# A change to a kernel

A Trainium2 kernel in raw Bass. Each change is traced through the code before it is run; then its result is given, and at the end why.

## The inputs

From the reference program:

~~~python
kernel_name = 'mk_adj_preln_d1_adj_r2_a1190a'
_drawn_inputs = setup_inputs
def setup_inputs(seed: int=0):
    np.random.seed(seed)
    _w = jnp.asarray
    def _rec_inputs():
        import jax
        import jax.numpy as jnp
        _gk = jax.random.key(seed)
        x = -0.0005207 + 1.001 * jax.random.normal(jax.random.fold_in(_gk, 1), (4096, 128), jnp.float32)
        _a = jax.random.bernoulli(jax.random.fold_in(_gk, 2), 0.00195312, (4096, 4096))
        _a = jnp.logical_or(_a, jnp.eye(4096, dtype=bool))
        _af = _a.astype(jnp.float32)
        _af = _af * jax.random.uniform(jax.random.fold_in(_gk, 3), (4096, 4096), jnp.float32, 0.05, 1)
        adj = _af
        return (x, adj)
    x, adj = _rec_inputs()
    def _L0_gnn_setup():
        import jax, jax.numpy as jnp
        import numpy as np
        D_IN = 128
        D_ATTN = 64
        STEPS = 2
        TOP_P = 0.9
        TAU = 1.0
        LN_EPS = 1e-05
        N_NODES = 4096
        def _top_p_attention(X, W1, W2, W3):
            q = X @ W1.T @ W2.T
            k = X @ W3.T
            logits = q @ k.T / TAU
            probs = jax.nn.softmax(logits, axis=-1)
            idx = jnp.argsort(-probs, axis=-1)
            sp = jnp.take_along_axis(probs, idx, axis=-1)
            cs = jnp.cumsum(sp, axis=-1)
            keep_sorted = cs - sp < TOP_P
            rows = jnp.arange(probs.shape[0])[:, None]
            mask = jnp.zeros(probs.shape, dtype=bool).at[rows, idx].set(keep_sorted)
            A = probs * mask
            return A / jnp.maximum(A.sum(-1, keepdims=True), 1e-12)
        key = jax.random.key(seed)
        ks = jax.random.split(key, 8)
        N, d, da, steps = (N_NODES, D_IN, D_ATTN, STEPS)
        X = jax.random.normal(ks[0], (N, d), dtype=jnp.float32)
        S = jax.random.uniform(ks[1], (N, N), dtype=jnp.float32)
        W1 = jax.random.normal(ks[2], (da, d), dtype=jnp.float32) / np.sqrt(d)
        W2 = jax.random.normal(ks[3], (da, da), dtype=jnp.float32) / np.sqrt(da)
        W3 = jax.random.normal(ks[4], (da, d), dtype=jnp.float32) / np.sqrt(d)
        U1 = jax.random.normal(ks[5], (steps, d, d), dtype=jnp.float32) / np.sqrt(d)
        U2 = jax.random.normal(ks[6], (steps, d, d), dtype=jnp.float32) / np.sqrt(d)
        ln_g = jnp.ones((d,), dtype=jnp.float32)
        ln_b = jnp.zeros((d,), dtype=jnp.float32)
        return {'X': X, 'S': S, 'W1': W1, 'W2': W2, 'W3': W3, 'U1': U1, 'U2': U2, 'ln_g': ln_g, 'ln_b': ln_b}
    _L0_gnn_all = _L0_gnn_setup()
    _L0_gnn_in = {k: v for k, v in _L0_gnn_all.items() if k in ('W1', 'W2', 'W3', 'U1', 'U2', 'ln_g', 'ln_b')}
    del _L0_gnn_all
    return {'x': x, 'adj': adj, 'L0_gnn_W1': _L0_gnn_in['W1'], 'L0_gnn_W2': _L0_gnn_in['W2'], 'L0_gnn_W3': _L0_gnn_in['W3'], 'L0_gnn_U1': _L0_gnn_in['U1'], 'L0_gnn_U2': _L0_gnn_in['U2'], 'L0_gnn_ln_g': _L0_gnn_in['ln_g'], 'L0_gnn_ln_b': _L0_gnn_in['ln_b']}
def setup_inputs(seed=0):
    import zlib
    import numpy as np
    out = dict(_drawn_inputs(seed))
    spreads = {'L0_gnn_ln_g': (1.0, 0.2), 'L0_gnn_ln_b': (0.0, 0.1)}
    factors = {}
    for name, (base, spread) in spreads.items():
        noise = np.random.default_rng([zlib.crc32(name.encode()), seed]).standard_normal(out[name].shape)
        drawn = base * np.exp(spread * noise) if base else spread * noise
        out[name] = jnp.asarray(drawn.astype(out[name].dtype))
    for name, factor in factors.items():
        out[name] = (out[name] * factor).astype(out[name].dtype)
    return out
~~~

## The kernel

This version passes the check below. Parts that the changes do not touch are left out, as marked.

~~~python
import math
from contextlib import ExitStack
import concourse.bass as bass
from concourse import mybir
F32 = mybir.dt.float32
BF16 = mybir.dt.bfloat16
I32 = mybir.dt.int32
U8 = mybir.dt.uint8
ALU = mybir.AluOpType
ACT = mybir.ActivationFunctionType
AX = mybir.AxisListType
P = 128
STEPS = 2
TOP_P = 0.9
LN_EPS = 1e-5
BANK = 512
BISECTIONS = 42
ROUND = 4e-6
EVALS = (1, 2)
GUESS = ((-14.8658, -0.6017, -0.04, -0.0704, 1.6025),
         (-12.0063, -0.1983, 0.487, -0.7893, 1.3023))
SAMPLE = 1024
AHEAD = (18.0, 17.0)
AHEAD_AGAIN = 14.0
SHRINK = 5.0
FEW = 30.0
PIECES = 16
ROUNDS = 6
def program(nc, x, adj, adj_t, w1, w2_t, w3_t, u1_t, u2_t, ln_g, ln_b, eye, out):
    N, D = x.shape
    DA = w1.shape[0]
    NT = N // P
    LN2 = math.log(2.0)
    LOG_NODES = math.log(N / math.sqrt(2 * math.pi))
    PAIRS = NT // 2
    CHUNK = 2 * BANK
    BUFS = 4
    NC = N // CHUNK
    NB = N // BANK
    JC = 4
    AB = 4
    AC = NT // JC
    FILLS = NT * NB + 2 * PAIRS
    xa_dram = nc.dram_tensor("xa_next", [N, D], F32, kind="Internal").ap()
    xf_dram = nc.dram_tensor("xf_next", [N, D], F32, kind="Internal").ap()
    z_dram = nc.dram_tensor("z_sum", [N, D], F32, kind="Internal").ap()
    def tiled(ap):
        return ap.rearrange("(t p) d -> p t d", p=P)
    with ExitStack() as ctx:
        def sb(name, shape, dt=F32):
            return ctx.enter_context(nc.sbuf_tensor(name, shape, dt))
        def sem(name):
            return ctx.enter_context(nc.semaphore(name))
        ps_logits = ctx.enter_context(nc.psum_tensor("ps_logits", [P, 2, CHUNK], F32))
        ps_turn = ctx.enter_context(nc.psum_tensor("ps_turn", [P, 2, BANK], F32))
        ps_att = ctx.enter_context(nc.psum_tensor("ps_att", [P, BANK], F32))
        ps_adj = ctx.enter_context(nc.psum_tensor("ps_adj", [P, BANK], F32))
        xa = sb("xa", [P, NT, D])
        xf = sb("xf", [P, NT, D])
        bufs = sb("bufs", [P, BUFS, N])
        probs_t = sb("probs_t", [P, NT, 2 * P])
        q_ab = sb("q_ab", [P, N], BF16)
        q_ac = sb("q_ac", [P, N], BF16)
        k_ab = sb("k_ab", [P, N], BF16)
        k_ba = sb("k_ba", [P, N], BF16)
        k_ca = sb("k_ca", [P, N], BF16)
        adj_buf = sb("adj_buf", [P, AB, JC, 2 * P])
        att_t = sb("att_t", [P, 2 * P])
        adj_out_t = sb("adj_out_t", [P, 2 * P])
        fin = sb("fin", [P, 2, 2, 2 * D])
        z_base = fin[:, 0, :, D:2 * D]
        z_pair = sb("z_pair", [P, 2, D])
        eye_sb = sb("eye_sb", [P, P])
        ones = sb("ones", [P, 1])
        zeros = sb("zeros", [P, 1])
        wq2 = sb("wq2", [D, 2, DA])
        wk2 = sb("wk2", [D, 2, DA])
        u_eye = sb("u_eye", [D, 2, 2 * D])
        u_last = sb("u_last", [D, 2, D])
        row_inv = sb("row_inv", [P, NT])
        kept_inv = sb("kept_inv", [P, NT])
        kept = sb("kept", [P, NT])
        chunk_max = sb("chunk_max", [P, NC])
        neg_max = sb("neg_max", [P, BUFS])
        stat = sb("stat", [P, 6, NT])
        s = sb("s", [P, 12])
        tests = sb("tests", [P, 12])
        flags = sb("flags", [P, 4])
        below = sb("below", [P, N])
        unused = sb("unused", [P, N], U8)
        w1_sb = below[0:DA, 0:D]
        w2t_sb = below[0:DA, D:D + DA]
        MOST = NT - 2
        z_most = bufs[:, 0, 0:MOST * D].rearrange("p (t d) -> p t d", d=D)
        adj_rows = xf[:].rearrange("p t d -> p (t d)")
        squares = bufs[:, 1, :].rearrange("p (t d) -> p t d", d=D)
        gain = q_ab[:, 0:2 * D].bitcast(F32)
        shift = q_ab[:, 2 * D:4 * D].bitcast(F32)
        small = sb("small", [P, 8 * PIECES])
        window = sb("window", [P, 8 * ROUNDS])
        window_sum = sb("window_sum", [P, 1 + 8 * ROUNDS])
        window_tmp = sb("window_tmp", [P, 8 * ROUNDS])
        bad = sb("bad", [P, 32])
        bad_t = sb("bad_t", [P, 32])
        bad_any = sb("bad_any", [P, 8])
        raw = sb("raw", [P, BUFS, 4])
        half_mass = sb("half_mass", [P, BUFS, 2])
        mass_of = sb("mass_of", [P, BUFS])
        expo = sb("expo", [P, BUFS, 4])
        point = sb("point", [P, BUFS, 4])
        top_of = sb("top_of", [P, BUFS])
        g = sb("g", [P, BUFS, 20])
        row_tmp = sb("row_tmp", [P, 2])
        row_sum = sb("row_sum", [P, NT])
        minus_one = sb("minus_one", [P, 1])
        halves = sb("halves", [P, 1])
        def build_tile(tile, tiles=2):
            return probs_t[:, tile:tile + tiles, :].rearrange("p a b -> p (a b)")
        x_t = [build_tile(2 * i) for i in range(2)]
        rest = [[build_tile(4 + 4 * i + 2 * w) for w in range(2)] for i in range(2)]
        part = [[[build_tile(12 + 6 * i + 3 * w + m, 1).bitcast(BF16) for m in range(3)] for w in range(2)]
                for i in range(2)]
        loaded_x = sem("loaded_x")
        loaded_w = sem("loaded_w")
        normed = sem("normed")
        squared = sem("squared")
        consts = sem("consts")
        wq_ready = sem("wq_ready")
        w_ready = sem("w_ready")
        xt_ready = sem("xt_ready")
        xt_copied = sem("xt_copied")
        qk_ready = sem("qk_ready")
        part1_ready = sem("part1_ready")
        part1_sub = sem("part1_sub")
        qk_split = sem("qk_split")
        part3_ready = sem("part3_ready")
        k_ba_placed = sem("k_ba_placed")
        k_ca_placed = sem("k_ca_placed")
        logits_ready = sem("logits_ready")
        logits_taken = sem("logits_taken")
        max_ready = sem("max_ready")
        exp_ready = sem("exp_ready")
        masked = sem("masked")
        kept_ready = sem("kept_ready")
        stats_ready = sem("stats_ready")
        guess_ready = sem("guess_ready")
        point_ready = sem("point_ready")
# ... lines 148 to 150 left out
        turn_full = sem("turn_full")
        turn_free = sem("turn_free")
        att_done = sem("att_done")
        att_copied = sem("att_copied")
        adj_done = sem("adj_done")
        adj_copied = sem("adj_copied")
        adj_loaded = [sem(f"adj_loaded{c}") for c in range(AB)]
        adj_used = sem("adj_used")
# ... lines 159 to 176 left out
        norm_parts = ((z_most, MOST, slice(0, MOST)), (z_pair[:], NT - MOST, slice(MOST, NT)))
        block = ctx.enter_context(nc.Block())
        def fill_of_turn(step, t):
            return FILLS * step + NB * t + 2 * max(0, (t - 1) // 2)
        def fill_of_finish(step, p):
            return fill_of_turn(step, min(2 * p + 2, NT - 1)) + NB
# ... lines 183 to 186 left out
        def moves(step, t):
            return EVALS[0] * t if step == 0 else EVALS[0] * NT + EVALS[1] * t
        def evals(step, t):
            return 2 * moves(step, t)
        STORES = 3
        def stored_before(step, p):
            return 16 * (STORES * p if step == 0 else STORES * PAIRS + p)
        @block.sync
        def _(sp):
# ... lines 196 to 205 left out
            def load_adj(step, p, chunks):
                n = AC * (PAIRS * step + p)
                for c in chunks:
                    src = adj_t[c * JC * P:(c + 1) * JC * P, bass.ts(p, 2 * P)].rearrange("(j q) i -> q j i", q=P)
                    if n + c >= AB:
                        sp.wait_ge(adj_used, n - AB + c + 1)
                    sp.dma_start(adj_buf[:, c % AB], src).then_inc(adj_loaded[c % AB], 16)
            def rows(ap, p):
                return tiled(ap)[:, bass.ts(p, 2), :]
            def store(step, p):
                sp.wait_ge(z_ready, PAIRS * step + p + 1)
                sp.dma_start(rows(z_dram, p), z_pair[:]).then_inc(stored, 16)
                if step == 0:
                    sp.dma_start(rows(xa_dram, p), fin[:, 0, :, D:2 * D]).then_inc(stored, 16)
                    sp.dma_start(rows(xf_dram, p), fin[:, 1, :, D:2 * D]).then_inc(stored, 16)
            def load_base(p):
                if p > 0:
                    sp.wait_ge(z_ready, PAIRS + p)
                sp.dma_start(z_base, rows(z_dram, p)).then_inc(z_base_loaded, 16)
            for step in range(STEPS):
                if step == 0:
                    load_adj(0, 0, range(AB))
                for p in range(PAIRS):
                    load_adj(step, p, range(AB, AC))
                    if p < PAIRS - 1:
                        load_adj(step, p + 1, range(AB))
                    if p > 0:
                        store(step, p - 1)
                    if step == 1:
                        load_base(p)
                if step == 0:
                    load_adj(1, 0, range(AB))
                    sp.wait_ge(stored, stored_before(0, PAIRS - 1))
                    sp.wait_ge(rows_summed, NT)
                    sp.dma_start(xf[:, 0:MOST, :], tiled(xf_dram)[:, 0:MOST, :]).then_inc(xf_most_loaded, 16)
                    sp.wait_ge(att_done, PAIRS)
                    sp.dma_start(xa[:, 0:MOST, :], tiled(xa_dram)[:, 0:MOST, :]).then_inc(xa_most_loaded, 16)
                    store(0, PAIRS - 1)
                    sp.wait_ge(stored, stored_before(1, 0))
                    sp.dma_start(xa[:, MOST:NT, :], tiled(xa_dram)[:, MOST:NT, :]).then_inc(xa_last_loaded, 16)
                    sp.dma_start(xf[:, MOST:NT, :], tiled(xf_dram)[:, MOST:NT, :]).then_inc(xf_last_loaded, 16)
            sp.wait_ge(adj_done, STEPS * PAIRS)
            sp.dma_start(xf[:], tiled(x)).then_inc(final_loaded, 16)
            sp.wait_ge(logits_ready, STEPS * NT * NC)
            sp.dma_start(gain, ln_g.unsqueeze(0).to_broadcast([P, D])).then_inc(final_loaded, 16)
            sp.dma_start(shift, ln_b.unsqueeze(0).to_broadcast([P, D])).then_inc(final_loaded, 16)
            sp.wait_ge(turn_full, fill_of_turn(1, NT - BUFS) + NB)
            sp.wait_ge(stored, stored_before(1, PAIRS - 1))
            sp.dma_start(z_most, tiled(z_dram)[:, 0:MOST, :]).then_inc(final_loaded, 16)
            for half, tiles in enumerate((slice(0, MOST), slice(MOST, NT))):
                sp.wait_ge(final_ready, half + 1)
                sp.dma_start(tiled(out)[:, tiles, :], xf[:, tiles, :]).then_inc(out_stored, 16)
            sp.wait_ge(out_stored, 32)
        @block.tensor
        def _(pe):
            pe.wait_ge(loaded_w, 16 * 11)
            for half in range(2):
                mm = pe.matmul(ps_att[:, half * DA:(half + 1) * DA], w1_sb, w2t_sb, start=True, stop=True)
            mm.then_inc(wq_ready, 1)
            def build_qk(step):
                for g in range(NB):
                    n = NB * step + g
                    if step == 0 and g == 0:
                        pe.wait_ge(normed, 1)
                        pe.wait_ge(w_ready, 1)
                    if step == 1 and g == 0:
                        pe.wait_ge(xa_most_loaded, 16)
                        pe.wait_ge(turn_free, FILLS)
                    if step == 1 and g == NB - 1:
                        pe.wait_ge(xa_last_loaded, 16)
                    turn_x(step, g)
                    if g > 0:
                        product(n - 1)
                product(NB * step + NB - 1)
            def turn_x(step, g):
                n = NB * step + g
                if n >= 2:
                    pe.wait_ge(xt_copied, n - 1)
                for j in range(BANK // P):
                    mm = pe.transpose(ps_turn[:, g % 2, j * P:(j + 1) * P], xa[:, 4 * g + j, :], eye_sb[:])
                mm.then_inc(xt_ready, 1)
            def product(n):
                pe.wait_ge(xt_copied, n + 1)
                if n >= 2:
                    pe.wait_ge(part1_sub, 2 * (n - 1))
                for w, weight in enumerate((wq2, wk2)):
                    mm = pe.matmul(ps_logits[:, n % 2, w * BANK:(w + 1) * BANK], weight[:].rearrange("p a b -> p (a b)"),
                                   x_t[n % 2], start=True, stop=True)
                mm.then_inc(qk_ready, 1)
            def logits_of(step, t, chunks=range(NC)):
                for c in chunks:
                    n = NC * NT * step + NC * t + c
                    if n >= 2:
                        pe.wait_ge(logits_taken, n - 1)
                    for b in range(2):
                        dst = ps_logits[:, c % 2, b * BANK:(b + 1) * BANK]
                        cols = slice((2 * c + b) * BANK, (2 * c + b + 1) * BANK)
                        for m, (q, k) in enumerate(((q_ab, k_ab), (q_ab, k_ba), (q_ac, k_ca))):
                            mm = pe.matmul(dst, q[:, bass.ts(t, P)], k[:, cols], start=(m == 0), stop=(m == 2))
                    mm.then_inc(logits_ready, 1)
            def turn(step, t):
                base = fill_of_turn(step, t)
                buf = t % BUFS
                pe.wait_ge(masked, NT * step + t + 1)
                for f in range(NB):
                    if base + f >= 2:
                        pe.wait_ge(turn_free, base + f - 1)
                    for j in range(BANK // P):
                        blk = BANK // P * f + j
                        mm = pe.transpose(ps_turn[:, f % 2, j * P:(j + 1) * P], bufs[:, buf, blk * P:(blk + 1) * P],
                                          eye_sb[:])
                    mm.then_inc(turn_full, 1)
            def att_product(step, p, tiles):
                if 0 in tiles:
                    pe.wait_ge(turn_free, fill_of_turn(step, 2 * p + 1) + NB)
                    if PAIRS * step + p > 0:
                        pe.wait_ge(att_copied, PAIRS * step + p)
                for j in tiles:
                    mm = pe.matmul(ps_att[:, 0:2 * P], xa[:, j, :], probs_t[:, j, :], start=(j == 0), stop=(j == NT - 1))
                if NT - 1 in tiles:
                    mm.then_inc(att_done, 1)
            def adj_product(step, p, chunks):
                n = PAIRS * step + p
                xf_in = xa if step == 0 else xf
                for c in chunks:
                    if c == 0 and n > 0:
                        pe.wait_ge(adj_copied, n)
                    pe.wait_ge(adj_loaded[c % AB], (n * (AC // AB) + c // AB + 1) * 16)
                    for j in range(JC):
                        mm = pe.matmul(ps_adj[:, 0:2 * P], xf_in[:, JC * c + j, :], adj_buf[:, c % AB, j, :],
                                       start=(c == 0 and j == 0), stop=False, skip_group_check=True)
                    mm.then_inc(adj_used, 1)
                if AC - 1 not in chunks:
                    return
                for tile in range(2):
                    mm = pe.matmul(ps_adj[:, tile * P:(tile + 1) * P], xf_in[:, 2 * p + tile, :], eye_sb[:], start=False,
                                   stop=(tile == 1), skip_group_check=True)
                mm.then_inc(adj_done, 1)
            def finish(step, p):
                n = PAIRS * step + p
                base = fill_of_finish(step, p)
                width = 2 * D if step == 0 else D
                for b, (src, ready) in enumerate(((att_t, att_copied), (adj_out_t, adj_copied))):
                    pe.wait_ge(ready, n + 1)
                    pe.wait_ge(turn_free, base + b - 1)
                    for tile in range(2):
                        mm = pe.matmul(ps_turn[:, b, tile * 2 * D:tile * 2 * D + width], src[:, tile * P:(tile + 1) * P],
                                       (u_eye if step == 0 else u_last)[:, b, :], start=True, stop=True)
                    mm.then_inc(turn_full, 1)
            for step in range(STEPS):
                build_qk(step)
                pe.wait_ge(qk_split, NB * (step + 1))
                pe.wait_ge(k_ca_placed, NB * (step + 1))
                pe.wait_ge(k_ba_placed, NB * (step + 1))
                for t in range(3):
                    logits_of(step, t)
                if step == 1:
                    pe.wait_ge(xf_most_loaded, 16)
                    pe.wait_ge(xf_last_loaded, 16)
                for t in range(NT + 1):
                    p, odd = t // 2, t % 2
                    ahead = t + 3 < NT
                    if t > 0:
                        turn(step, t - 1)
                    if ahead:
                        logits_of(step, t + 3, range(0, 2))
                    if odd:
                        adj_product(step, p, range(0, AC // 2))
                    elif p > 0:
                        att_product(step, p - 1, range(0, NT // 2))
                    if ahead:
                        logits_of(step, t + 3, range(2, NC))
                    if odd:
                        adj_product(step, p, range(AC // 2, AC))
                        if p > 0:
                            finish(step, p - 1)
                    elif p > 0:
                        att_product(step, p - 1, range(NT // 2, NT))
                finish(step, PAIRS - 1)
        @block.scalar
        def _(act):
            def load_rows(t):
                if t > 0:
                    act.wait_ge(rows_summed, t)
                act.dma_start(adj_rows, adj[t * P:(t + 1) * P, :]).then_inc(rows_loaded, 16)
            def sum_rows(t):
                act.wait_ge(rows_loaded, 16 * (t + 1))
                act.activation(adj_rows, adj_rows, ACT.Copy, accum_out=row_sum[:, t:t + 1]).then_inc(rows_summed, 1)
            load_rows(0)
            act.wait_ge(squared, 1)
            act.activation(bufs[:, 0, :], xa[:].rearrange("p t d -> p (t d)"), ACT.Square).then_inc(squared, 1)
            act.wait_ge(squared, 3)
            act.activation(stat[:, 3, :], stat[:, 2, :], ACT.Sqrt).then_inc(squared, 1)
            act.wait_ge(wq_ready, 1)
            act.activation(wq2[:].rearrange("p a b -> p (a b)"), ps_att[:, 0:2 * DA], ACT.Copy).then_inc(w_ready, 1)
            def build_qk(step):
                first, end = NB * step, NB * (step + 1)
                lo, hi = slice(0, DA), slice(DA, 2 * DA)
                take_x(first)
                for n in range(first, end):
                    if n + 1 < end:
                        take_x(n + 1)
                    i = n % 2
                    act.wait_ge(qk_ready, n + 1)
                    if n >= 2:
                        act.wait_ge(qk_split, n - 1)
                        act.wait_ge(k_ca_placed, n - 1)
                        act.wait_ge(k_ba_placed, n - 1)
                    for w in range(2):
                        act.activation(part[i][w][0], ps_logits[:, i, w * BANK:(w + 1) * BANK], ACT.Copy)\
                            .then_inc(part1_ready, 1)
                    for w in range(2):
                        act.wait_ge(part1_sub, 2 * n + w + 1)
                        act.activation(part[i][w][1], rest[i][w], ACT.Copy).then_inc(part1_ready, 1)
                    act.wait_ge(part1_ready, 4 * n + 4)
                    cols = slice((n - first) * BANK, (n - first + 1) * BANK)
                    act.activation(k_ba[lo, cols], part[i][1][1][lo, :], ACT.Copy)
                    act.activation(k_ba[hi, cols], part[i][1][0][hi, :], ACT.Copy).then_inc(k_ba_placed, 1)
            def take_x(n):
                act.wait_ge(xt_ready, n + 1)
                if n >= 2:
                    act.wait_ge(qk_ready, n - 1)
                act.activation(x_t[n % 2], ps_turn[:, n % 2, :], ACT.Copy).then_inc(xt_copied, 1)
            def sample(step, t):
                n, buf = NT * step + t, t % BUFS
                sampled = unused[:, 0:SAMPLE]
                act.wait_ge(max_ready, n + 1)
                if step == 0 and t >= 1:
                    act.wait_ge(eval_ready, evals(step, t))
                if step == 1:
                    act.wait_ge(eval_ready, evals(step, max(t - 1, 0)) + (2 if t > 0 else 0))
                act.activation(sampled, bufs[:, buf, 0:SAMPLE], ACT.Copy, accum_out=raw[:, buf, 0:1])\
                    .then_inc(stats_ready, 1)
                act.wait_ge(stats_ready, 2 * n + 1)
                act.activation(sampled, bufs[:, buf, 0:SAMPLE], ACT.Square, bias=neg_max[:, buf:buf + 1],
                               accum_out=raw[:, buf, 1:2]).then_inc(stats_ready, 1)
                act.wait_ge(stats_ready, 2 * n + 2)
            def exp_of(step, t):
                buf = t % BUFS
                for half in range(2):
                    cols = slice(half * (N // 2), (half + 1) * (N // 2))
                    act.activation(bufs[:, buf, cols], bufs[:, buf, cols], ACT.Exp, bias=neg_max[:, buf:buf + 1],
                                   accum_out=half_mass[:, buf, half:half + 1]).then_inc(exp_ready, 1)
            def measure(step, t, m):
                n, buf = moves(step, t) + m, t % BUFS
                act.wait_ge(guess_ready, guess_count[step, t, m])
                act.activation(point[:, buf, 0:1], expo[:, buf, 0:1], ACT.Exp).then_inc(point_ready, 1)
                act.wait_ge(point_ready, n + 1)
                act.wait_ge(exp_ready, 2 * (NT * step + t + 1))
                act.wait_ge(eval_ready, 2 * n)
                act.activation(unused[:], bufs[:, buf, :], ACT.Relu, scale=-1.0, bias=point[:, buf, 0:1],
                               accum_out=raw[:, buf, 2:3]).then_inc(eval_ready, 1)
                act.wait_ge(density_ready, n + 1)
                act.activation(point[:, buf, 1:4], expo[:, buf, 1:4], ACT.Exp).then_inc(nodes_ready, 1)
                act.wait_ge(eval_ready, 2 * n + 1)
                act.activation(unused[:], bufs[:, buf, :], ACT.Sign, scale=-1.0, bias=point[:, buf, 0:1],
                               accum_out=raw[:, buf, 3:4]).then_inc(eval_ready, 1)
            def take_turned(step, t):
                base, par = fill_of_turn(step, t), t % 2
                for f in range(NB):
                    act.wait_ge(turn_full, base + f + 1)
                    act.activation(probs_t[:, 4 * f:4 * f + 4, par * P:(par + 1) * P],
                                   ps_turn[:, f % 2, :].rearrange("p (j i) -> p j i", i=P),
                                   ACT.Copy).then_inc(turn_free, 1)
            def copy_adj(step, p):
                n = PAIRS * step + p
                act.wait_ge(adj_done, n + 1)
                if n > 0:
                    act.wait_ge(turn_full, fill_of_finish(step, p - 1) + 2 if p > 0 else FILLS * step)
                act.activation(adj_out_t[:], ps_adj[:, 0:2 * P], ACT.Copy).then_inc(adj_copied, 1)
            def copy_att(step, p):
                n = PAIRS * step + p
                act.wait_ge(att_done, n + 1)
                act.activation(att_t[:], ps_att[:, 0:2 * P], ACT.Copy).then_inc(att_copied, 1)
            def take_finished(step, p, b):
                width = 2 * D if step == 0 else D
                base = fill_of_finish(step, p)
                act.wait_ge(turn_full, base + b + 1)
                if b == 0:
                    act.wait_ge(kept_ready, PAIRS * step + p + 1)
                    if PAIRS * step + p > 0:
                        act.wait_ge(stored, stored_before(step, p))
                        act.wait_ge(z_ready, PAIRS * step + p)
                elif step == 0:
                    act.wait_ge(row_inv_ready, p + 1)
                inv = kept_inv if b == 0 else row_inv
                for tile in range(2):
                    last = act.activation(fin[:, b, tile, 0:width], ps_turn[:, b, tile * 2 * D:tile * 2 * D + width],
                                          ACT.Copy, scale=inv[:, bass.ds(2 * p + tile, 1)])
                    last.then_inc(fin_ready, 1)
                act.drain().then_inc(turn_free, 1)
            def square(half):
                act.wait_ge(final_stat, 4 * half + 1)
                z, _, tiles = norm_parts[half]
                act.activation(squares[:, tiles, :], z, ACT.Square).then_inc(final_stat, 1)
            def root(half):
                act.wait_ge(final_stat, 4 * half + 3)
                tiles = norm_parts[half][2]
                act.activation(stat[:, 3, tiles], stat[:, 2, tiles], ACT.Sqrt).then_inc(final_stat, 1)
            for step in range(STEPS):
                build_qk(step)
                act.wait_ge(qk_split, NB * (step + 1))
                act.wait_ge(k_ca_placed, NB * (step + 1))
                act.wait_ge(k_ba_placed, NB * (step + 1))
                for t in range(2):
                    sample(step, t)
                    exp_of(step, t)
                    if t == 0:
                        measure(step, 0, 0)
                if step == 1:
                    measure(step, 0, 1)
                    measure(step, 1, 0)
                for t in range(NT):
                    p, odd = t // 2, t % 2
                    if t > 0:
                        if step == 0:
                            load_rows(t)
                        take_turned(step, t - 1)
                    if not odd and p > 0:
                        copy_adj(step, p - 1)
                    if odd and p > 0:
                        copy_att(step, p - 1)
                    if step == 0 and t + 1 < NT:
                        measure(step, t + 1, 0)
                    if t + 2 < NT:
                        sample(step, t + 2)
                        exp_of(step, t + 2)
                    if step == 0:
                        sum_rows(t)
                    if step == 1 and t + 1 < NT:
                        measure(step, t + 1, 1)
                    if step == 1 and t + 2 < NT:
                        measure(step, t + 2, 0)
                    if odd and p > 0:
                        take_finished(step, p - 1, 0)
                        take_finished(step, p - 1, 1)
                copy_adj(step, PAIRS - 1)
                take_turned(step, NT - 1)
                if step == 1:
                    square(0)
                copy_att(step, PAIRS - 1)
                take_finished(step, PAIRS - 1, 0)
                take_finished(step, PAIRS - 1, 1)
            root(0)
            square(1)
            root(1)
        @block.gpsimd
        def _(pool):
            pool.memset(ones[:], 1.0).then_inc(consts, 1)
            pool.memset(zeros[:], 0.0).then_inc(consts, 1)
            pool.memset(minus_one[:], -1.0).then_inc(consts, 1)
            pool.memset(halves[:], -0.5).then_inc(consts, 1)
            pool.wait_ge(consts, 4)
            def add_z(step, p):
                n = PAIRS * step + p
                restart()
                pool.wait_ge(fin_ready, 4 * (n + 1))
                if n > 0:
                    pool.wait_ge(stored, stored_before(step, p))
                link(pool.tensor_tensor(z_pair[:], fin[:, 0, :, 0:D], fin[:, 1, :, 0:D], ALU.add))
                if step == 0:
                    pool.tensor_tensor(z_pair[:], z_pair[:], xa[:, bass.ts(p, 2), :], ALU.add).then_inc(z_ready, 1)
                else:
                    pool.wait_ge(z_base_loaded, (p + 1) * 16)
                    pool.tensor_tensor(z_pair[:], z_pair[:], z_base, ALU.add).then_inc(z_ready, 1)
            links = [0]
            def link(ins):
                links[0] += 1
                ins.then_inc(pool_seq, 1)
                pool.wait_ge(pool_seq, links[0])
            def beside(ins):
                links[0] += 1
                ins.then_inc(pool_seq, 1)
            def restart():
                pool.sem_clear(pool_seq)
                links[0] = 0
            mul, add, sub, low, high = ALU.mult, ALU.add, ALU.subtract, ALU.min, ALU.max
            def density(par):
                mean, inv_var, base, tilt, qi, q = (g[:, par, i:i + 1] for i in range(6))
                x, log_n, minus_x_log_n, minus_log_n = (expo[:, par, i:i + 1] for i in range(4))
                link(pool.tensor_scalar(qi, x, mean, inv_var, sub, mul))
                link(pool.tensor_scalar(q, x, mean, qi, sub, mul))
                link(pool.tensor_scalar(q, q, -0.5, base, mul, add))
                link(pool.tensor_scalar(log_n, q, 0.0, None, high))
                link(pool.tensor_scalar(minus_log_n, log_n, -1.0, None, mul))
                link(pool.tensor_scalar(minus_x_log_n, minus_log_n, x, None, sub))
                pool.sem_inc(density_ready, 1)
                link(pool.tensor_scalar(tilt, qi, 0.5, -0.5, mul, add))
            def first_guess(step, t):
                n, par = NT * step + t, t % BUFS
                mean, inv_var, base, log_var, _, var, most = (g[:, par, i:i + 1] for i in range(7))
                mass, x = mass_of[:, par:par + 1], expo[:, par, 0:1]
                w = GUESS[step]
# ... lines 599 to 602 left out
                link(pool.tensor_scalar(mean, raw[:, par, 0:1], 1.0 / SAMPLE, neg_max[:, par:par + 1], mul, add))
                link(pool.tensor_scalar(base, mean, mean, None, mul))
                link(pool.tensor_scalar(var, var, 1.0 / SAMPLE, base, mul, sub))
                link(pool.tensor_scalar(var, var, 1e-6, None, high))
                link(pool.tensor_copy(log_var, var.bitcast(I32)))
                link(pool.tensor_scalar(log_var, log_var, log_scale, log_shift, mul, add))
                link(pool.tensor_scalar(base, log_var, -0.5, LOG_NODES, mul, add))
                link(pool.tensor_scalar(most, mean, w[1], w[0] + w[4] * log_shift, mul, add))
                link(pool.tensor_scalar(most, var, w[2], most, mul, add))
# ... lines 612 to 620 left out
            def next_guess(step, t, m):
                par = t % BUFS
                last = m == EVALS[step] - 1
                n = moves(step, t) + m
                tilt, most, slope, offset, x0, n0, sign0, move, scale, grown, few, twice = (
# ... lines 626 to 631 left out
                link(pool.tensor_tensor(slope, inv_n, halves[:], mul))
                link(pool.tensor_scalar(offset, inv_n, (AHEAD[step] if last else 0.0) - N / 2.0, None, mul))
                if last:
                    link(pool.tensor_scalar(twice, nodes, 2.0, None, mul))
                if m > 0:
# ... lines 637 to 647 left out
                link(pool.tensor_tensor(move, sign, slope, mul))
                if last:
                    link(pool.tensor_scalar(move, move, offset, None, add))
                    (beside if m > 0 else link)(pool.tensor_scalar(few, move, twice, sign, mul, add))
# ... lines 652 to 664 left out
                link(pool.tensor_scalar(move, move, grown, 0.9, mul, low))
                if not last:
                    link(pool.tensor_scalar(x, move, -0.9, x, high, add))
                    pool.sem_inc(guess_ready, 1)
# ... lines 669 to 676 left out
            def place_k(step):
                lo, hi = slice(0, DA), slice(DA, 2 * DA)
                for g in range(NB):
                    n = NB * step + g
                    cols = slice(g * BANK, (g + 1) * BANK)
                    parts = part[n % 2][1]
                    pool.wait_ge(part3_ready, n + 1)
                    pool.tensor_copy(k_ca[lo, cols], parts[2][lo, :])
                    pool.tensor_copy(k_ca[hi, cols], parts[0][hi, :]).then_inc(k_ca_placed, 1)
# ... lines 686 to 717 left out
        def _(dve):
            chain = [0]
            def link(ins):
                chain[0] += 1
                ins.then_inc(dve_seq, 1)
                dve.wait_ge(dve_seq, chain[0])
            def restart():
                dve.sem_clear(dve_seq)
                chain[0] = 0
            def spread(v):
                return v.unsqueeze(2).to_broadcast([P, NT, D])
# ... lines 729 to 735 left out
            dve.wait_ge(squared, 2)
            link(dve.tensor_reduce(stat[:, 0, :], bufs[:, 0, :].rearrange("p (t d) -> p t d", d=D), AX.X, ALU.add))
            dve.tensor_scalar(stat[:, 2, :], stat[:, 0, :], 1.0 / D, LN_EPS, ALU.mult, ALU.add).then_inc(squared, 1)
            dve.wait_ge(squared, 4)
# ... lines 740 to 742 left out
            def build_qk(step):
                lo, hi = slice(0, DA), slice(DA, 2 * DA)
                for g in range(NB):
                    n = NB * step + g
                    i = n % 2
                    cols = slice(g * BANK, (g + 1) * BANK)
                    for w in range(2):
                        dve.wait_ge(part1_ready, 4 * n + w + 1)
                        dve.tensor_tensor(rest[i][w], ps_logits[:, i, w * BANK:(w + 1) * BANK], part[i][w][0],
                                          ALU.subtract).then_inc(part1_sub, 1)
                    for w in (1, 0):
# ... lines 754 to 766 left out
            def take(step, t, c):
                n, buf = NT * step + t, t % BUFS
                dve.wait_ge(logits_ready, NC * n + c + 1)
                if c == 0 and n >= BUFS:
                    last = n - BUFS
                    dve.wait_ge(turn_full, fill_of_turn(last // NT, last % NT) + NB)
                if c == 0 and n > 0:
                    dve.wait_ge(max_ready, n)
                dve.tensor_scalar(bufs[:, buf, c * CHUNK:(c + 1) * CHUNK], ps_logits[:, c % 2, :], 1.0, None,
                                  ALU.mult, ALU.max, accum_out=chunk_max[:, c:c + 1]).then_inc(logits_taken, 1)
            def maximum(step, t):
                n, buf = NT * step + t, t % BUFS
                dve.wait_ge(logits_taken, NC * n + NC)
                dve.tensor_reduce(neg_max[:, buf:buf + 1], chunk_max[:], AX.X, ALU.max, negate=True)\
                    .then_inc(max_ready, 1)
            assert NC == 4
# ... lines 783 to 789 left out
            def all_bad(other=lambda: None):
                link(dve.transpose(bad_t[:], bad[:]))
                link(dve.tensor_reduce(bad_any[:, 0:1], bad_t[:], AX.X, ALU.max))
                for quad in range(1, 4):
                    chain[0] += 1
                    dve.tensor_copy(bad_any[0:1, quad:1 + quad], bad_any[32 * quad:32 * quad + 1, 0:1]).then_inc(dve_seq, 1)
                dve.wait_ge(dve_seq, chain[0])
                chain[0] += 1
                dve.tensor_reduce(bad_any[0:1, 5:6], bad_any[0:1, 0:4], AX.X, ALU.max).then_inc(dve_seq, 1)
                other()
                dve.wait_ge(dve_seq, chain[0])
                return dve.value_load(bad_any[0:1, 5:6].bitcast(I32))
            def window_cut(e, par, between=lambda: None):
                total, top = mass_of[:, par:par + 1], top_of[:, par:par + 1]
                link(dve.scalar_tensor_tensor(out=below[:], in0=e, scalar=top, in1=e, op0=is_le, op1=mul, accum_out=tail))
                link(dve.tensor_scalar(lack, total, TOP_P - 1.0, tail, mul, add))
                width = N // PIECES
                for i in range(PIECES):
                    chain[0] += 1
                    dve.max(small[:, 8 * i:8 * i + 8], below[:, i * width:(i + 1) * width]).then_inc(dve_seq, 1)
                chain[0] += 2
                dve.tensor_scalar(least, total, -ROUND, lack, mul, add).then_inc(dve_seq, 1)
# ... lines 812 to 831 left out
            def window_failed():
                link(dve.tensor_reduce(bad[:, 0:1], flags[:, 0:3], AX.X, ALU.max))
                link(dve.tensor_scalar(cut, cut_test, 1.0, None, mul))
                link(dve.scalar_tensor_tensor(out=window_tmp[:], in0=window[:], scalar=cut, in1=window[:], op0=is_gt,
                                              op1=mul, accum_out=over))
# ... lines 837 to 874 left out
            def drop_ties(e):
                link(dve.reciprocal(up, cut))
                link(dve.tensor_scalar(gate, lack, over, up, sub, mul))
                link(dve.tensor_scalar(gate, gate, 0.5, 1.0, ALU.max, add))
                link(dve.tensor_scalar(below[:], e, cut, None, ALU.is_equal))
                link(dve.tensor_tensor_scan(below[:], below[:], below[:], 0.0, add, ALU.max))
                link(dve.scalar_tensor_tensor(out=below[:], in0=below[:], scalar=gate, in1=e, op0=is_ge, op1=mul))
                link(dve.scalar_tensor_tensor(out=e, in0=below[:], scalar=cut, in1=e, op0=ALU.not_equal, op1=mul))
            def search(step, t):
                par = t % BUFS
                e = bufs[:, par, :]
                ahead = t + 3 < NT
                def take_two(c):
                    if ahead:
                        take(step, t + 3, c)
                        take(step, t + 3, c + 1)
# ... lines 891 to 930 left out
            def invert_rows(p):
                dve.wait_ge(rows_summed, 2 * p + 2)
                link(dve.tensor_scalar(row_tmp[:], row_sum[:, bass.ts(p, 2)], 1.0, None, ALU.add))
                dve.reciprocal(row_inv[:, bass.ts(p, 2)], row_tmp[:]).then_inc(row_inv_ready, 1)
# ... lines 935 to 946 left out
                def over_rows(v):
                    return v.unsqueeze(2).to_broadcast([P, n, D])
# ... lines 949 to 966 left out
def kernel(x, adj, L0_gnn_W1, L0_gnn_W2, L0_gnn_W3, L0_gnn_U1, L0_gnn_U2, L0_gnn_ln_g, L0_gnn_ln_b):
# ... lines 968 to 984 left out
    args = [nc.dram_tensor(n, a.shape, F32, kind="ExternalInput").ap() for n, a in arrays.items()]
    out = nc.dram_tensor("out", arrays["x"].shape, F32, kind="ExternalOutput").ap()
# ... lines 987 to 990 left out
~~~

## The check

Each version is built for the chip and then run in the instruction-level simulator with its race detector on. The run must end, and the outputs must be finite and agree with the reference within bounds. A version can fail by a data race, a semaphore race, a deadlock, NaN or inf, wrong values, a read of memory that it has not written, or a refusal by the build. The simulator fills memory that was never written with NaN and refuses most reads of bytes that still belong to an earlier tile.

## Change 1, to the kernel above

~~~diff
--- before.py
+++ after.py
@@ -35,6 +35,7 @@
     PAIRS = NT // 2
     CHUNK = 2 * BANK
     BUFS = 4
+    BANKS = 3
     NC = N // CHUNK
     NB = N // BANK
     JC = 4
@@ -52,9 +53,9 @@
         def sem(name):
             return ctx.enter_context(nc.semaphore(name))
         ps_logits = ctx.enter_context(nc.psum_tensor("ps_logits", [P, 2, CHUNK], F32))
-        ps_turn = ctx.enter_context(nc.psum_tensor("ps_turn", [P, 2, BANK], F32))
-        ps_att = ctx.enter_context(nc.psum_tensor("ps_att", [P, BANK], F32))
-        ps_adj = ctx.enter_context(nc.psum_tensor("ps_adj", [P, BANK], F32))
+        ps_turn = ctx.enter_context(nc.psum_tensor("ps_turn", [P, BANKS, BANK], F32))
+        ps_out = ctx.enter_context(nc.psum_tensor("ps_out", [P, BANK], F32))
+        ps_att, ps_adj = ps_out[:, 0:2 * P], ps_out[:, 2 * P:4 * P]
         xa = sb("xa", [P, NT, D])
         xf = sb("xf", [P, NT, D])
         bufs = sb("bufs", [P, BUFS, N])
@@ -308,18 +309,17 @@
                 buf = t % BUFS
                 pe.wait_ge(masked, NT * step + t + 1)
                 for f in range(NB):
-                    if base + f >= 2:
-                        pe.wait_ge(turn_free, base + f - 1)
+                    if base + f >= BANKS:
+                        pe.wait_ge(turn_free, base + f - BANKS + 1)
                     for j in range(BANK // P):
                         blk = BANK // P * f + j
-                        mm = pe.transpose(ps_turn[:, f % 2, j * P:(j + 1) * P], bufs[:, buf, blk * P:(blk + 1) * P],
+                        mm = pe.transpose(ps_turn[:, (base + f) % BANKS, j * P:(j + 1) * P], bufs[:, buf, blk * P:(blk + 1) * P],
                                           eye_sb[:])
                     mm.then_inc(turn_full, 1)
             def att_product(step, p, tiles):
                 if 0 in tiles:
                     pe.wait_ge(turn_free, fill_of_turn(step, 2 * p + 1) + NB)
-                    if PAIRS * step + p > 0:
-                        pe.wait_ge(att_copied, PAIRS * step + p)
+                    pe.wait_ge(adj_copied, PAIRS * step + p + 1)
                 for j in tiles:
                     mm = pe.matmul(ps_att[:, 0:2 * P], xa[:, j, :], probs_t[:, j, :], start=(j == 0), stop=(j == NT - 1))
                 if NT - 1 in tiles:
@@ -329,7 +329,7 @@
                 xf_in = xa if step == 0 else xf
                 for c in chunks:
                     if c == 0 and n > 0:
-                        pe.wait_ge(adj_copied, n)
+                        pe.wait_ge(att_copied, n)
                     pe.wait_ge(adj_loaded[c % AB], (n * (AC // AB) + c // AB + 1) * 16)
                     for j in range(JC):
                         mm = pe.matmul(ps_adj[:, 0:2 * P], xf_in[:, JC * c + j, :], adj_buf[:, c % AB, j, :],
@@ -347,9 +347,9 @@
                 width = 2 * D if step == 0 else D
                 for b, (src, ready) in enumerate(((att_t, att_copied), (adj_out_t, adj_copied))):
                     pe.wait_ge(ready, n + 1)
-                    pe.wait_ge(turn_free, base + b - 1)
+                    pe.wait_ge(turn_free, base + b - BANKS + 1)
                     for tile in range(2):
-                        mm = pe.matmul(ps_turn[:, b, tile * 2 * D:tile * 2 * D + width], src[:, tile * P:(tile + 1) * P],
+                        mm = pe.matmul(ps_turn[:, (base + b) % BANKS, tile * 2 * D:tile * 2 * D + width], src[:, tile * P:(tile + 1) * P],
                                        (u_eye if step == 0 else u_last)[:, b, :], start=True, stop=True)
                     mm.then_inc(turn_full, 1)
             for step in range(STEPS):
@@ -465,7 +465,7 @@
                 for f in range(NB):
                     act.wait_ge(turn_full, base + f + 1)
                     act.activation(probs_t[:, 4 * f:4 * f + 4, par * P:(par + 1) * P],
-                                   ps_turn[:, f % 2, :].rearrange("p (j i) -> p j i", i=P),
+                                   ps_turn[:, (base + f) % BANKS, :].rearrange("p (j i) -> p j i", i=P),
                                    ACT.Copy).then_inc(turn_free, 1)
             def copy_adj(step, p):
                 n = PAIRS * step + p
@@ -490,7 +490,7 @@
                     act.wait_ge(row_inv_ready, p + 1)
                 inv = kept_inv if b == 0 else row_inv
                 for tile in range(2):
-                    last = act.activation(fin[:, b, tile, 0:width], ps_turn[:, b, tile * 2 * D:tile * 2 * D + width],
+                    last = act.activation(fin[:, b, tile, 0:width], ps_turn[:, (base + b) % BANKS, tile * 2 * D:tile * 2 * D + width],
                                           ACT.Copy, scale=inv[:, bass.ds(2 * p + tile, 1)])
                     last.then_inc(fin_ready, 1)
                 act.drain().then_inc(turn_free, 1)
~~~

### Trace

1. The hunks, in order.
   - `BANKS = 3` is a new constant.
   - `ps_turn` grows from 2 to 3 banks. `ps_att` and `ps_adj` become column halves 0:256 and 256:512 of the one-bank `ps_out`.
   - `turn`: the `turn_free` wait becomes `base + f - BANKS + 1`, and the bank becomes `(base + f) % BANKS`.
   - `att_product`: the wait on `att_copied` is replaced by `adj_copied >= PAIRS * step + p + 1`.
   - `adj_product`: the wait on `adj_copied >= n` is replaced by `att_copied >= n`.
   - `finish`: the wait becomes `base + b - BANKS + 1`, and the bank `(base + b) % BANKS`.
   - `take_turned` and `take_finished` read with the same bank expressions.

2. Space and names. `ps_logits` takes 2 x 1024 x 4 = 8 KiB, `ps_turn` 3 x 2 KiB = 6 KiB, and `ps_out` 2 KiB. The sum is 16,384 bytes, exactly the eight banks the Trainium skill's PSUM page gives, and the old sum was the same. Every tensor is a whole number of banks, and no matmul output straddles one. `ps_att[:, 0:2 * P]` covers all 256 columns of its view. The setup product writes columns 0:128 of it, and `wq2` is read from there. Each `P, 256` fp32 output is 1 KiB.

3. Does any user of `ps_turn` still count modulo 2? `turn_x` uses `g % 2` and `take_x` uses `n % 2`. NB = 8 is even, so the two agree, and both stay on banks 0 and 1. Entering step 1, `pe.wait_ge(turn_free, FILLS)` requires all 288 fills of step 0 to be taken, so any bank is free. Leaving `build_qk`, `product` has waited for `xt_copied` of the last x fill, so banks 0 and 1 have been read before `turn(step, 0)` writes them.

4. Fill numbers. FILLS = 32*8 + 32 = 288. PE order is turn(0), turn(1), turn(2), finish(0), turn(3), turn(4), finish(1).
   - Starts: turn(0) 0, turn(1) 8, turn(2) 16, finish(0) at 16+8 = 24, turn(3) at 24+2 = 26, turn(4) at 34, finish(1) at 42. They are contiguous.
   - End: turn(30) is at 240+28 = 268, finish(14) at 276, turn(31) at 248+30 = 278, finish(15) at 286 and 287.
   - ACT takes in the same order: `take_turned(t-1)` then, for odd t, `take_finished(p-1)`. After the loop come `take_turned(31)` and `take_finished(15)`.

   Writer and reader therefore name the same bank for each fill.

5. Is a bank overwritten before it is read? Fill F goes to bank F % 3, last used by fill F-3. The wait demands `turn_free >= F - 2`, which means fills 0 to F-3 are freed. Fill 3 waits for 1, and fill 24 (finish(0), b=0) waits for 22 and writes bank 0, last used by fill 21. Fills 0, 1 and 2 need no wait in step 0; bank 2 is fresh. Step 1 starts at 288, and 288 % 3 = 0. Bank 2 was last fill 287, covered by the wait for 288. The increments come from ACT alone: each `take_turned` activation carries one, and `take_finished` puts its on a `drain` after both reads. That meets the PSUM page's rule that a standalone increment belongs on a drain.

6. What did the older, tighter `finish` wait also protect? It forced `turn_free >= base` at b=1. The inputs `att_t` and `adj_out_t` have their own `wait_ge(ready, n + 1)`. `copy_adj` overwrites `adj_out_t` only after `turn_full` reaches `fill_of_finish(step, p - 1) + 2`, both finish fills. `copy_att(p)` follows `att_done` p+1, which PE raises after finish(p-1), and matmuls complete in program order. `probs_t` is guarded by `att_product`'s exact wait, and a rewrite of the same parity follows a later `turn_full`. Nothing leans on the removed slack.

7. Shared bank `ps_out`: do the accumulation groups interleave? A `start=True` matmul clears the bits of the whole bank, so an open neighbour group would lose its partial sum. PE at t=1 runs adj(0) in both halves; t=2 runs att(0) in both halves; t=3 adj(1), finish(0); t=4 att(1). The last are t=31 adj(15) and t=32 att(15). Between the halves of one product only `logits_of` runs, on `ps_logits`. The groups alternate whole. The identity matmuls closing adj(p) come before att(p) starts, so their bits are still set. Clearing bits leaves finished data alone.

8. Bank collision between PE and the ACT copies. att(n) waits for `adj_copied >= n+1`, so `copy_adj(n)` has completed before PE writes the bank. adj(n) waits for `att_copied >= n`, so copies 0 to n-1 are done. The removed wait (att on `att_copied`) is implied: att(n) follows adj(n) on PE, which waited for it. The removed `adj_copied >= n` is implied the same way by att(n-1). At n=0, the wq2 read of `ps_att` precedes `w_ready`, on which PE waits in `build_qk`. For step 1, adj(16) waits for 16 att copies.

9. Can the new waits form a cycle? At PE t=2p, att(p-1) waits for `copy_adj(p-1)`. ACT runs it at its t=2p, right after `take_turned(2p-1)`, whose completion att already required. Its own needs are `adj_done` from PE t=2p-1 and finish(p-2)'s fills, also issued at t=2p-1. For p-1=0 in step 1 it needs `turn_full >= 288`. All precede att. The last pair's `copy_adj` follows the loop and needs adj(15) and finish(14), both issued at t=31.

10. At PE t=2p+1, adj(p) waits for `copy_att(p-1)`, later on ACT than the old `copy_adj(p-1)`. ACT must finish iteration 2p first.
    - `sample(2p+2)` needs logits issued at PE t=2p-1.
    - `take_turned(2p)` needs turn(2p), issued ahead of adj(p). That turn already required `masked` for tile 2p.
    - `copy_att(p-1)` needs `att_done` from PE t=2p.

    The second half of tile 2p+4's logits is delayed, but its taker is the search for tile 2p+1, not tile 2p. The bodies of `search`, `first_guess` and `next_guess` are partly left out; their visible inputs for tiles 2p+1 and 2p+2 come from finished logits and ACT sums.

11. SP: `load_adj(p+1, ...)` waits for adj(p) use, then `store(p-1)` waits for `z_ready`, produced after finish(p-1) at PE t=2p+1. The copy that adj(p) awaits needs no store of p-1. `take_finished(p-2)`, earlier on ACT, needs stores only up to p-3, issued in an earlier SP iteration. No cycle closes.

12. Group checks. adj matmuls carry `skip_group_check=True` and close with `stop=(tile == 1)`; att starts and stops plainly over its own columns. att starts only once the adj group has ended. The Trainium skill does not say how a group checker treats two halves of a bank; this is a small remaining doubt.

13. Weighing. No printed line leaves an access unordered or a group broken. The riskiest new access is att(p)'s `start=True` write into the bank just holding adj(p)'s result, closed by `pe.wait_ge(adj_copied, PAIRS * step + p + 1)`. Its mirror is closed by `pe.wait_ge(att_copied, n)`. The forecast is a pass.

Verdict before the run: it passes the check (chance of passing: 89 in 100).

### Result

The version passed the check. It also gave the right result on a Trainium2 chip.

## Why change 1 passed

A near version failed with a data race:

~~~text
PsumBankConflict: PSUM bank conflict (core 0): PE WRITE(ps_out) and the earlier Activation READ(ps_out) both use PSUM bank 7, partitions 0-31, and nothing orders them: the earlier instruction is Activation instruction #109 and engine PE is only synchronized with Activation instructions through #108.
Prior Instruction I-8239 : ACT Activation wait:S[adj_done]>=1 out=[dt.float32@adj_out_t_set:[[256, 128], [1, 256]]] in=[dt.float32@ps_out_set+256:[[512, 128], [1, 256]], 0, 1, 0] func=ActivationFunctionType.Copy  update:S[adj_copied]++1
[cut]
~~~

From that version to this one:

~~~diff
--- before.py
+++ after.py
@@ -320,6 +320,5 @@
                 if 0 in tiles:
                     pe.wait_ge(turn_free, fill_of_turn(step, 2 * p + 1) + NB)
-                    if PAIRS * step + p > 0:
-                        pe.wait_ge(att_copied, PAIRS * step + p)
+                    pe.wait_ge(adj_copied, PAIRS * step + p + 1)
                 for j in tiles:
                     mm = pe.matmul(ps_att[:, 0:2 * P], xa[:, j, :], probs_t[:, j, :], start=(j == 0), stop=(j == NT - 1))
@@ -331,5 +330,5 @@
                 for c in chunks:
                     if c == 0 and n > 0:
-                        pe.wait_ge(adj_copied, n)
+                        pe.wait_ge(att_copied, n)
                     pe.wait_ge(adj_loaded[c % AB], (n * (AC // AB) + c // AB + 1) * 16)
                     for j in range(JC):
~~~

The riskiest point is that `ps_att` and `ps_adj` become column halves of the single-bank `ps_out`. PE writing one half while ACT copies the other is then a conflict, although the columns are disjoint. The PSUM page gives the rule: two engines must not touch the same bank and quadrant at once, even at disjoint columns. The message applies it.

The products alternate adj(n), att(n), adj(n+1) on PE, and each must wait for the copy of the previous product:
- `pe.wait_ge(adj_copied, PAIRS * step + p + 1)` orders `copy_adj(n)` before att(n).
- `pe.wait_ge(att_copied, n)` orders `copy_att(n-1)` before adj(n).

The near version kept the two-bank waits, where each product waited only for the previous copy of its own half. For pair 0, att had no copy wait. Its `turn_free` wait reached 16, which ends with ACT's `take_turned(0, 1)`. The message fits: PE is synchronized through Activation #108, while #109 reads `ps_out_set+256`, waits for `adj_done>=1` and raises `adj_copied`, so it is the first `copy_adj`. The PE write is likely `att_product(0, 0, ...)`. The mirror pair, adj(1) against `copy_att(0)`, was also unordered there, but no message shows it.

Each product is issued whole before the other starts. Clearing the bank's written bits therefore cuts no open group.

The trace in hindsight. The forecast was right. Step 8 decided it, by pairing each PE write with the other half's copy, and step 7 closed the accumulation-bit risk. Recounted: fills 0, 8, 16, 24, 26, 34, 42 and 268, 276, 278, 286 are contiguous within each group; fill 24 waits for 22 and reuses bank 0 from fill 21; PSUM totals 16,384 bytes. Step 10 rested partly on left-out bodies of `search`, `first_guess` and `next_guess`; the completed run settles that no deadlock occurs. Step 12 left open how a group check treats two halves of one bank; the build and run accepted it.

To carry over. When two PSUM accumulators are merged into halves of one bank, check that each PE product waits for the other engine's copy of the previous product in that bank, whichever half it used, and that no accumulation group is open when the other half starts.
